# A change to a kernel

A Trainium2 kernel in raw Bass. Each change is traced through the code before it is run; then its result is given, and at the end why.

## The kernel

This version passes the check below.

~~~python
from contextlib import ExitStack
import concourse.bass as bass
from concourse import mybir
F32 = mybir.dt.float32
F32R = mybir.dt.float32r
I32 = mybir.dt.int32
ALU = mybir.AluOpType
ACTF = mybir.ActivationFunctionType
AX = mybir.AxisListType
def autoint(nc, X, table, WQ, WK, WV, WR, W1, b1, W2, b2, W3, b3, Wlin, out):
    BATCH, F = X.shape
    VOCAB = table.shape[0] // F
    D = table.shape[1]
    L = WQ.shape[0]
    H = 2
    DH = D // H
    N1, N2 = W1.shape[1], W2.shape[1]
    TB = 128
    TILES = BATCH // TB
    NP = TB // 2
    UP = 4
    C = UP * F
    UL = NP // UP
    NU = L * UL
    SL = 4
    GROUPS = NU // SL
    XC = NP * F
    FC = (F + 1) // 2
    LASTW = (F - 2 * (FC - 1)) * D
    BK = 4
    NB = FC // BK
    HF = H * F
    KR = 64 + F
    W = 512
    KC = N1 // 128
    ctx = ExitStack()
    with ctx:
        def sb(name, shape, dt=F32):
            return ctx.enter_context(nc.sbuf_tensor(name, shape, dt))
        def bank(name):
            return ctx.enter_context(nc.psum_tensor(name, [128, W], F32))
        def sem(name):
            return ctx.enter_context(nc.semaphore(name))
        ident = sb("ident", [128, 128])
        ones = sb("ones", [128, 2, DH])
        ones_c = sb("ones_c", [128, 1])
        sel_f = sb("sel_f", [40, UP, KR])
        sel = sb("sel", [40, UP * KR], F32R)
        w_in = sb("w_in", [D, 2 * L, D])
        wT = sb("wT", [D, 2 * L, D])
        w_all = sb("w_all", [128, L, 4 * 128])
        w_grp = sb("w_grp", [128, GROUPS, 4 * 128])
        w_y = sb("w_y", [128, 2 * 128])
        w_r = sb("w_r", [128, 128])
        w1 = sb("w1", [128, FC, N1])
        w2 = sb("w2", [128, KC, N2])
        b1_b = sb("b1_b", [128, N1])
        b2_b = sb("b2_b", [128, N2])
        w3_b = sb("w3_b", [128, N2])
        b3_b = sb("b3_b", [128, 1])
        wl_in = sb("wl_in", [F, 2, D])
        wl = sb("wl", [128, F])
        idx_in = sb("idx_in", [128, TILES, F], I32)
        f_off = sb("f_off", [128, F], I32)
        idx = sb("idx", [128, TILES * F], I32)
        idx_t = sb("idx_t", [128, F], I32)
        emb = sb("emb", [128, F * D])
        embT = sb("embT", [128, FC, TB])
        xs = sb("xs", [128, (L + 1) * XC])
        x_bd = sb("x_bd", [128, 2, UP, KR])
        yv = sb("yv", [128, 2, UP, HF + D])
        v_sb = sb("v_sb", [128, SL, UP, D])
        s_sb = sb("s_sb", [KR, 2, UP, HF])
        p_sb = sb("p_sb", [KR, 2, UP, H, F])
        mx = sb("mx", [HF, 2 * UP])
        mhl = sb("mhl", [40, HF], F32R)
        rden = sb("rden", [128, C])
        att = sb("att", [128, C])
        pre = sb("pre", [128, SL, C])
        prod = sb("prod", [128, NP, F])
        red = sb("red", [128, TILES * NP])
        h1 = sb("h1", [128, N1])
        h1T = sb("h1T", [128, KC, 128])
        h2 = sb("h2", [128, N2])
        h2w = sb("h2w", [128, N2])
        dnn = sb("dnn", [128, TILES])
        att_o = sb("att_o", [128, TILES])
        dnn_o = sb("dnn_o", [128, TILES])
        tot = sb("tot", [128, TILES])
        y_out = sb("y_out", [TILES, 128])
        Yb, Tb, Ob, Hb = (bank(n) for n in ("Yb", "Tb", "Ob", "Hb"))
        SV = [ctx.enter_context(nc.psum_tensor(n, [128, 2 * W], F32)) for n in ("SV0", "SV1")]
        PW = HF + D
        TRB = [Tb, Yb, SV[0]]
        def sv_view(slot, rows, lo, hi):
            return SV[slot][rows, :].rearrange("q (b w) -> q b w", w=W)[:, :, 0:2 * PW].rearrange(
                "q b (p c) -> q b p c", c=PW)[:, :, :, lo:hi]
        def sv_at(slot, p, rows, lo, hi):
            at = (p // 2) * W + (p % 2) * PW
            return SV[slot][rows, at + lo:at + hi]
        ld_w = sem("ld_w")
        ld_i = sem("ld_i")
        ld_d = sem("ld_d")
        pre_pool = sem("pre_pool")
        pre_dve = sem("pre_dve")
        pre_pe = sem("pre_pe")
        weights_ready = sem("weights_ready")
        idx_ready = sem("idx_ready")
        gathered = sem("gathered")
        tr_ps = sem("tr_ps")
        embT_ready = sem("embT_ready")
        l1_ps = sem("l1_ps")
        h1_ready = sem("h1_ready")
        h1T_ps = sem("h1T_ps")
        h1T_ready = sem("h1T_ready")
        l2_ps = sem("l2_ps")
        x0_ready = sem("x0_ready")
        h_free = sem("h_free")
        lin_free = sem("lin_free")
        idx_copied = sem("idx_copied")
        red_done = sem("red_done")
        dchain = sem("dchain")
        pe_passed = sem("pe_passed")
        pool_passed = sem("pool_passed")
        x_copied = sem("x_copied")
        w_ready = sem("w_ready")
        y_ps = sem("y_ps")
        y_ready = sem("y_ready")
        s_ps = sem("s_ps")
        s_ready = sem("s_ready")
        t_ps = sem("t_ps")
        m_ready = sem("m_ready")
        mt_ps = sem("mt_ps")
        hi_ready = sem("hi_ready")
        mhl_ready = sem("mhl_ready")
        e_ps = sem("e_ps")
        p_ready = sem("p_ready")
        o_ps = sem("o_ps")
        rden_ready = sem("rden_ready")
        att_ready = sem("att_ready")
        pre_ready = sem("pre_ready")
        x_new = sem("x_new")
        fin_pe = sem("fin_pe")
        fin_dve = sem("fin_dve")
        fin_act = sem("fin_act")
        stored = sem("stored")
        LD_W = 16 * (2 + 2 * L + 2 * L + 2)
        LD_D = 16 * 7
        block = ctx.enter_context(nc.Block())
        def each_group(eng, tile, step, last):
            for s in range(SL):
                step(tile, 0, s, 0)
            with eng.Fori(1, GROUPS) as g:
                for s in range(SL):
                    step(tile, g, s, 1)
            for s in range(SL):
                step(tile, None, s, 2)
                last(s)
        def w_count(tile, g, k):
            return (tile * GROUPS + g) * 2 + k
        def has(part, s, k):
            return (part == 0 and s - k >= 0) or part == 1 or (part == 2 and s - k < 0)
        def count(tile, g, part, s, k):
            return tile * NU + (NU if part == 2 else g * SL) + s - k + 1
        @block.sync
        def _(sp):
            sp.dma_start(idx_in[:], X.rearrange("(t p) f -> p t f", p=TB)).then_inc(ld_i, 16)
            sp.dma_start(w_in[:, 0:L, :], WQ.rearrange("l d c -> d l c")).then_inc(ld_w, 16)
            sp.dma_start(w_in[:, L:2 * L, :], WK.rearrange("l d c -> d l c")).then_inc(ld_w, 16)
            sp.wait_ge(pre_pool, 1)
            for l in range(L):
                for e in range(2):
                    lo = 64 * e
                    sp.dma_start(w_all[lo:lo + D, l, 256 + lo:256 + lo + D], WR[l]).then_inc(ld_w, 16)
                    sp.dma_start(w_all[lo:lo + D, l, 384:384 + D], WV[l]).then_inc(ld_w, 16)
            for e in range(2):
                sp.dma_start(wl_in[:, e, :], Wlin.rearrange("(f d) o -> f (d o)", f=F)).then_inc(ld_w, 16)
            sp.dma_start(w1[:, 0:FC - 1, :],
                         W1[0:(FC - 1) * 128, :].rearrange("(c p) n -> p c n", p=128)).then_inc(ld_d, 16)
            sp.dma_start(w1[0:LASTW, FC - 1, :], W1[(FC - 1) * 128:, :]).then_inc(ld_d, 16)
            sp.dma_start(w2[:], W2.rearrange("(c p) n -> p c n", p=128)).then_inc(ld_d, 16)
            sp.dma_start(b1_b[:], b1[None, :].to_broadcast([128, N1])).then_inc(ld_d, 16)
            sp.dma_start(b2_b[:], b2[None, :].to_broadcast([128, N2])).then_inc(ld_d, 16)
            sp.dma_start(w3_b[:], W3.rearrange("n o -> o n").to_broadcast([128, N2])).then_inc(ld_d, 16)
            sp.dma_start(b3_b[:], b3[None, :].to_broadcast([128, 1])).then_inc(ld_d, 16)
            sp.wait_ge(fin_act, 1)
            sp.dma_start(out.rearrange("(t p) o -> t (p o)", p=128), y_out[:]).then_inc(stored, 16)
            sp.wait_ge(stored, 16)
        @block.gpsimd
        def _(pool):
            nc.gpsimd.memset(w_all[:], 0.0).then_inc(pre_pool, 1)
            nc.gpsimd.iota(f_off[:], pattern=[[VOCAB, F]], base=0, channel_multiplier=0).then_inc(pre_pool, 1)
            nc.gpsimd.memset(ident[:], 0.0).then_inc(pre_pool, 1)
            nc.gpsimd.memset(sel_f[:], 0.0).then_inc(pre_pool, 1)
            pool.wait_ge(pre_pool, 4)
            nc.gpsimd.affine_select(out=ident[:], in_=ident[:], compare_op=ALU.not_equal, fill=1.0, base=0,
                                    pattern=[[-1, 128]], channel_multiplier=1).then_inc(pre_pool, 1)
            for part, row0 in enumerate((0, 32)):
                for e in range(2):
                    cols = sel_f[:, :, 64 * e:64 * e + F]
                    done = nc.gpsimd.affine_select(out=cols, in_=cols, compare_op=ALU.not_equal, fill=-1.0, base=-row0 - e,
                                                   pattern=[[-2, UP], [0, F]], channel_multiplier=1)
                done.then_inc(pre_pool, 1)
                if part == 0:
                    pool.wait_ge(pre_pool, 6)
            def gather():
                for f in range(F):
                    nc.gpsimd.indirect_dma_start(
                        out=emb[:, f * D:(f + 1) * D], out_offset=None, in_=table,
                        in_offset=bass.IndirectOffsetOnAxis(ap=idx_t[:, f:f + 1], axis=0),
                    ).then_inc(gathered, 16)
            pool.wait_ge(idx_ready, 1)
            nc.gpsimd.tensor_copy(idx_t[:], idx[:, 0:F]).then_inc(idx_copied, 1)
            pool.wait_ge(idx_copied, 1)
            gather()
            def lin(tile):
                pool.wait_ge(x_new, tile * NU + NU)
                nc.gpsimd.tensor_tensor(prod[:], xs[:, L * XC:(L + 1) * XC].rearrange("p (n f) -> p n f", f=F),
                                        wl[:, None, :].to_broadcast([128, NP, F]), ALU.mult).then_inc(lin_free, 1)
            with pool.Fori(0, TILES - 1) as tile:
                pool.wait_ge(tr_ps, (tile + 1) * NB)
                nc.gpsimd.tensor_copy(idx_t[:], idx[:, bass.ds((tile + 1) * F, F)]).then_inc(idx_copied, 1)
                pool.wait_ge(idx_copied, tile + 2)
                pool.sem_inc(pool_passed, 1)
                gather()
                lin(tile)
            lin(TILES - 1)
        @block.tensor
        def _(pe):
            pe.wait_ge(pre_pool, 5)
            pe.wait_ge(ld_w, LD_W)
            for k in range(2 * L):
                nc.tensor.transpose(Yb[0:D, k * D:(k + 1) * D], w_in[:, k, :], ident[0:D, 0:D])
            nc.tensor.transpose(Tb[0:128, 0:F], wl_in[:].rearrange("f e d -> f (e d)"),
                                ident[0:F, 0:F]).then_inc(pre_pe, 1)
            pe.wait_ge(pre_dve, 1)
            for l in range(L):
                for h in range(H):
                    for e in range(2):
                        last = nc.tensor.matmul([SV[1], SV[0]][h][64 * e:64 * e + D, l * D:(l + 1) * D],
                                                wT[DH * h:DH * (h + 1), l, :],
                                                wT[DH * h:DH * (h + 1), L + l, :], start=True, stop=True)
            last.then_inc(pre_pe, 1)
            def embed(tile):
                pe.wait_ge(gathered, (tile + 1) * (16 * F))
                for k in range(NB):
                    if k >= 3:
                        pe.wait_ge(embT_ready, tile * NB + (k - 2))
                    for c in range(BK):
                        n = k * BK + c
                        w = LASTW if n == FC - 1 else 128
                        last = nc.tensor.transpose(TRB[k % 3][0:w, c * 128:(c + 1) * 128],
                                                   emb[:, n * 128:n * 128 + w], ident[:])
                    last.then_inc(tr_ps, 1)
                pe.wait_ge(h_free, tile + 1)
                pe.wait_ge(embT_ready, (tile + 1) * NB)
                for n in range(FC):
                    w = LASTW if n == FC - 1 else 128
                    last = nc.tensor.matmul(Hb[:], embT[0:w, n, :], w1[0:w, n, :], start=(n == 0), stop=(n == FC - 1))
                last.then_inc(l1_ps, 1)
            def step(tile, g, s, part):
                def cnt(k):
                    return count(tile, g, part, s, k)
                if has(part, s, 3):
                    pe.wait_ge(p_ready, cnt(3))
                    pe.sem_inc(pe_passed, 1)
                elif has(part, s, 1):
                    pe.wait_ge(y_ready, cnt(1))
                    pe.sem_inc(pe_passed, 1)
                if has(part, s, 2):
                    pe.wait_ge(m_ready, cnt(2))
                    nc.tensor.transpose(Hb[0:2 * UP, 0:HF], mx[:], ident[0:HF, 0:HF]).then_inc(mt_ps, 1)
                if has(part, s, 1):
                    pe.wait_ge(x_copied, cnt(1))
                    for p in range(UP):
                        last = nc.tensor.matmul(sv_at((s - 1) % 2, p, slice(0, KR), 0, PW),
                                                x_bd[:, (s - 1) % 2, p, :], yv[:, (s - 1) % 2, p, :],
                                                start=(p % 2 == 0), stop=(p % 2 == 1), skip_group_check=True)
                    last.then_inc(s_ps, 1)
                if has(part, s, 0):
                    if s == 0:
                        pe.wait_ge(w_ready, w_count(tile, g, 1))
                    for h in range(H):
                        last = nc.tensor.matmul(Yb[:, h * C:(h + 1) * C], w_y[:, h * 128:(h + 1) * 128],
                                                xs[:, bass.ds((g * SL + s) * C, C)], start=True, stop=True)
                    last.then_inc(y_ps, 1)
                if has(part, s, 2):
                    pe.wait_ge(mhl_ready, cnt(2))
                    for p in range(UP):
                        last = nc.tensor.matmul(sv_at(s % 2, p, slice(0, KR), 0, HF), sel[:, p * KR:(p + 1) * KR],
                                                mhl[:], start=False, stop=True, skip_group_check=True)
                    last.then_inc(e_ps, 1)
                if has(part, s, 1):
                    pe.wait_ge(s_ready, cnt(1))
                    for p in range(UP):
                        last = nc.tensor.transpose(Tb[0:HF, p * 128:p * 128 + KR], s_sb[:, (s - 1) % 2, p, :],
                                                   ident[0:KR, 0:KR])
                    last.then_inc(t_ps, 1)
                if has(part, s, 3):
                    if part == 1 or has(part, s, 4):
                        pe.wait_ge(pre_ready, cnt(4))
                    if part == 1 and s < 3:
                        at = (g * SL + (s - 3)) * C
                    else:
                        at = ((NU if part == 2 else g * SL) + s - 3) * C
                    if s == 3 and part < 2:
                        pe.wait_ge(w_ready, w_count(tile, g, 2))
                    nc.tensor.matmul(Ob[:, 2 * C:3 * C], w_r[:], xs[:, bass.ds(at, C)], start=True, stop=True)
                    for e in range(2):
                        for h in range(H):
                            po = 64 * e + DH * h
                            nc.tensor.matmul(Ob[po:po + DH, C:2 * C], ones[0:KR, e, :], p_sb[:, (s - 3) % 2, :, h, :],
                                             start=True, stop=True)
                    for p in range(UP):
                        for e in range(2):
                            for h in range(H):
                                lo, po = 64 * e, 64 * e + DH * h
                                last = nc.tensor.matmul(Ob[po:po + DH, p * F:(p + 1) * F],
                                                        v_sb[lo:lo + F, (s - 3) % SL, p, DH * h:DH * (h + 1)],
                                                        p_sb[lo:lo + F, (s - 3) % 2, p, h, :],
                                                        start=True, stop=True)
                    last.then_inc(o_ps, 1)
            def tile_body(tile):
                embed(tile)
                pe.wait_ge(x0_ready, tile + 1)
                pe.sem_inc(pe_passed, 1)
                def last(s):
                    if s == 0:
                        pe.wait_ge(h1_ready, tile + 1)
                        for k in range(KC):
                            t = nc.tensor.transpose(Yb[:, k * 128:(k + 1) * 128], h1[:, k * 128:(k + 1) * 128], ident[:])
                        t.then_inc(h1T_ps, 1)
                    if s == 1:
                        pe.wait_ge(h1T_ready, tile + 1)
                        for k in range(KC):
                            t = nc.tensor.matmul(Hb[:, 0:N2], h1T[:, k, :], w2[:, k, :], start=(k == 0), stop=(k == KC - 1))
                        t.then_inc(l2_ps, 1)
                each_group(pe, tile, step, last)
            pe.wait_ge(weights_ready, 1)
            pe.wait_ge(ld_d, LD_D)
            with pe.Fori(0, TILES) as tile:
                tile_body(tile)
            pe.wait_ge(red_done, TILES)
            for t in range(TILES):
                for e in range(2):
                    lo = 64 * e
                    last = nc.tensor.matmul(Yb[lo:lo + NP, t:t + 1], red[lo:lo + D, t * NP:(t + 1) * NP],
                                            ones_c[lo:lo + D, :], start=True, stop=True)
            last.then_inc(fin_pe, 1)
            pe.wait_ge(fin_dve, 2)
            nc.tensor.transpose(Tb[0:TILES, 0:128], tot[:], ident[:]).then_inc(fin_pe, 1)
        @block.scalar
        def _(act):
            def step(tile, g, s, part):
                def cnt(k):
                    return count(tile, g, part, s, k)
                if has(part, s, 1):
                    act.wait_ge(s_ps, cnt(1))
                    nc.scalar.copy(s_sb[:, (s - 1) % 2, :, :].rearrange("q (b p) c -> q b p c", p=2),
                                   sv_view((s - 1) % 2, slice(0, KR), 0, HF)).then_inc(s_ready, 1)
                    nc.scalar.copy(v_sb[0:KR, (s - 1) % SL, :, :].rearrange("q (b p) c -> q b p c", p=2),
                                   sv_view((s - 1) % 2, slice(0, KR), HF, PW))
                if has(part, s, 0):
                    act.wait_ge(y_ps, cnt(0))
                    nc.scalar.copy(yv[:, s % 2, :, 0:HF].rearrange("q p (h f) -> q h p f", h=H),
                                   Yb[:, 0:H * C].rearrange("q (h p f) -> q h p f", h=H, p=UP)).then_inc(y_ready, 1)
                if has(part, s, 2):
                    act.wait_ge(e_ps, cnt(2))
                    nc.scalar.activation(p_sb[:, s % 2, :, :, :].rearrange("q (b p) h f -> q b p (h f)", p=2),
                                         sv_view(s % 2, slice(0, KR), 0, HF), ACTF.Exp).then_inc(p_ready, 1)
                if has(part, s, 4):
                    act.wait_ge(pre_ready, cnt(4))
                    if part == 1:
                        at = (g * SL + (s - 4 + UL)) * C
                    else:
                        at = ((NU if part == 2 else 0) + s - 4 + UL) * C
                    nc.scalar.activation(xs[:, bass.ds(at, C)], pre[:, s, :], ACTF.Relu).then_inc(x_new, 1)
            with act.Fori(0, TILES) as tile:
                for k in range(NB):
                    act.wait_ge(tr_ps, tile * NB + (k + 1))
                    src = TRB[k % 3]
                    if k == NB - 1:
                        n = BK - 1
                        nc.scalar.copy(embT[:, k * BK:k * BK + n, :].rearrange("q c b -> q (c b)"), src[:, 0:n * 128])
                        nc.scalar.copy(embT[0:LASTW, k * BK + n, :], src[0:LASTW, n * 128:W]).then_inc(embT_ready, 1)
                    else:
                        nc.scalar.copy(embT[:, k * BK:(k + 1) * BK, :].rearrange("q c b -> q (c b)"),
                                       src[:, 0:W]).then_inc(embT_ready, 1)
                act.wait_ge(lin_free, tile + 1)
                def last(s):
                    if s == 0:
                        act.wait_ge(h1T_ps, tile + 1)
                        nc.scalar.activation(h1T[:].rearrange("q k b -> q (k b)"), Yb[:], ACTF.Relu).then_inc(h1T_ready, 1)
                each_group(act, tile, step, last)
            act.wait_ge(fin_pe, 2)
            nc.scalar.activation(y_out[:], Tb[0:TILES, 0:128], ACTF.Sigmoid).then_inc(fin_act, 1)
        @block.vector
        def _(dve):
            nc.vector.memset(x_bd[:], 0.0)
            nc.vector.memset(mhl[:].bitcast(F32), 0.0)
            nc.vector.memset(ones[:], 0.0).then_inc(h_free, 1)
            dve.wait_ge(h_free, 1)
            dve.wait_ge(ld_i, 16)
            dve.wait_ge(pre_pool, 7)
            nc.vector.tensor_tensor(idx[:].rearrange("q (t f) -> q t f", f=F), idx_in[:],
                                    f_off[:, None, :].to_broadcast([128, TILES, F]), ALU.add).then_inc(idx_ready, 1)
            nc.vector.memset(ones_c[:], 1.0)
            for e in range(2):
                nc.vector.memset(ones[64 * e:64 * e + 32, e, :], 1.0)
                nc.vector.memset(ones[64 * e + 32:64 * e + F, e, :], 1.0)
            nc.vector.tensor_copy(sel[:], sel_f[:].rearrange("q p j -> q (p j)")).then_inc(lin_free, 1)
            dve.wait_ge(pre_pe, 1)
            nc.vector.tensor_copy(wl[:], Tb[:, 0:F])
            nc.vector.tensor_copy(wT[:].rearrange("q k d -> q (k d)"), Yb[0:D, 0:2 * L * D]).then_inc(pre_dve, 1)
            dve.wait_ge(pre_pe, 2)
            for e in range(2):
                lo = 64 * e
                for h in range(H):
                    last = nc.vector.tensor_copy(
                        w_all[lo:lo + D, :, h * 128 + lo:h * 128 + lo + D],
                        [SV[1], SV[0]][h][lo:lo + D, 0:L * D].rearrange("q (l d) -> q l d", l=L))
            last.then_inc(dchain, 1)
            dve.wait_ge(dchain, 1)
            for l in range(L):
                n = GROUPS // L
                last = nc.vector.tensor_copy(w_grp[:, l * n:(l + 1) * n, :],
                                             w_all[:, l:l + 1, :].to_broadcast([128, n, 512]))
            last.then_inc(weights_ready, 1)
            dve.wait_ge(weights_ready, 1)
            dve.wait_ge(ld_d, LD_D)
            def step(tile, g, s, part):
                def cnt(k):
                    return count(tile, g, part, s, k)
                if has(part, s, 4):
                    dve.wait_ge(o_ps, cnt(4))
                if part < 2:
                    if s == 0:
                        nc.vector.tensor_copy(w_y[:], w_grp[:, bass.ds(g, 1), 0:256].rearrange(
                            "q g c -> q (g c)")).then_inc(w_ready, 1)
                    if s == 3:
                        nc.vector.tensor_copy(w_r[:], w_grp[:, bass.ds(g, 1), 256:384].rearrange(
                            "q g c -> q (g c)")).then_inc(w_ready, 1)
                if has(part, s, 2):
                    dve.wait_ge(mt_ps, cnt(2))
                    nc.vector.tensor_copy(mhl[0:2 * UP, :], Hb[0:2 * UP, 0:HF]).then_inc(hi_ready, 1)
                    dve.wait_ge(hi_ready, cnt(2))
                    nc.vector.tensor_tensor(mhl[32:32 + 2 * UP, :], Hb[0:2 * UP, 0:HF],
                                            mhl[0:2 * UP, :].bitcast(F32), ALU.subtract).then_inc(mhl_ready, 1)
                if part < 2:
                    if s < 2:
                        nc.vector.tensor_copy(yv[:, s, :, HF:HF + D],
                                              w_grp[:, bass.ds(g, 1), 384:384 + D].to_broadcast([128, UP, D]))
                    for e in range(2):
                        lo = 64 * e
                        done = nc.vector.tensor_copy(x_bd[lo:lo + D, s % 2, :, lo:lo + F],
                                                     xs[lo:lo + D, bass.ds((g * SL + s) * C, C)].rearrange("q (p f) -> q p f", p=UP))
                    done.then_inc(x_copied, 1)
                if has(part, s, 4):
                    nc.vector.reciprocal(rden[:], Ob[:, C:2 * C]).then_inc(rden_ready, 1)
                    dve.wait_ge(rden_ready, cnt(4))
                    nc.vector.tensor_tensor(att[:], Ob[:, 0:C], rden[:], ALU.mult).then_inc(att_ready, 1)
                    dve.wait_ge(att_ready, cnt(4))
                    nc.vector.tensor_tensor(pre[:, s, :], Ob[:, 2 * C:3 * C], att[:], ALU.add).then_inc(pre_ready, 1)
                if has(part, s, 1):
                    dve.wait_ge(t_ps, cnt(1))
                    nc.vector.tensor_reduce(mx[:], Tb[0:HF, :].rearrange("q (n j) -> q n j", j=64)[:, :, 0:F],
                                            AX.X, ALU.max).then_inc(m_ready, 1)
            with dve.Fori(0, TILES) as tile:
                for k in range(NB):
                    dve.wait_ge(embT_ready, tile * NB + (k + 1))
                    for e in range(2):
                        for odd in range(2):
                            n = BK - 1 if odd and k == NB - 1 else BK
                            src = embT[64 * odd:64 * odd + D, k * BK:k * BK + n, NP * e:NP * (e + 1)]
                            dst = xs[64 * e:64 * e + D, 0:XC].rearrange("q (p f) -> q f p", f=F)
                            f0 = 2 * BK * k + odd
                            last = nc.vector.tensor_copy(dst[:, f0:f0 + 2 * (n - 1) + 1:2, :], src)
                last.then_inc(x0_ready, 1)
                dve.wait_ge(x0_ready, tile + 1)
                dve.wait_ge(l1_ps, tile + 1)
                nc.vector.tensor_tensor(h1[:], Hb[:], b1_b[:], ALU.add).then_inc(h1_ready, 1)
                def last_steps(s):
                    if s == 1:
                        dve.wait_ge(l2_ps, tile + 1)
                        nc.vector.tensor_tensor(h2[:], Hb[:, 0:N2], b2_b[:], ALU.add).then_inc(h_free, 1)
                        dve.wait_ge(h_free, tile + 2)
                        nc.vector.scalar_tensor_tensor(out=h2w[:], in0=h2[:], scalar=0.0, in1=w3_b[:],
                                                       op0=ALU.max, op1=ALU.mult).then_inc(dchain, 1)
                        dve.wait_ge(dchain, tile * 2 + 2)
                        nc.vector.tensor_reduce(dnn[:, bass.ds(tile, 1)], h2w[:], AX.X, ALU.add).then_inc(dchain, 1)
                each_group(dve, tile, step, last_steps)
                dve.wait_ge(lin_free, tile + 2)
                nc.vector.tensor_reduce(red[:, bass.ds(tile * NP, NP)], prod[:], AX.X, ALU.add).then_inc(red_done, 1)
            dve.wait_ge(fin_pe, 1)
            nc.vector.tensor_scalar(att_o[:], Yb[:, 0:TILES], 0.0, None, ALU.max)
            nc.vector.tensor_scalar(dnn_o[:], dnn[:], b3_b[:, 0:1], 0.0, ALU.add, ALU.max).then_inc(fin_dve, 1)
            dve.wait_ge(fin_dve, 1)
            nc.vector.tensor_tensor(tot[:], att_o[:], dnn_o[:], ALU.add).then_inc(fin_dve, 1)
_INS = ["r_X", "L0_rec_emb_table", "L0_rec_WQ", "L0_rec_WK", "L0_rec_WV", "L0_rec_WR", "L0_rec_W1", "L0_rec_b1",
        "L0_rec_W2", "L0_rec_b2", "L0_rec_W3", "L0_rec_b3", "L0_rec_Wlin"]
def kernel(**inputs):
    import numpy as np
    import concourse.bacc as bacc
    from concourse.bass_utils import run_bass_kernel_spmd
    nc = bacc.Bacc("TRN2", target_bir_lowering=False, num_devices=1)
    arrays, args = {}, []
    for name in _INS:
        a = np.ascontiguousarray(inputs[name])
        arrays[name] = a
        args.append(nc.dram_tensor(name, a.shape, mybir.dt.from_np(a.dtype), kind="ExternalInput").ap())
    out = nc.dram_tensor("y", (inputs["r_X"].shape[0], 1), F32, kind="ExternalOutput").ap()
    autoint(nc, *args, out)
    r = run_bass_kernel_spmd(nc, [arrays], core_ids=[0])
    return r.results[0]["y"]
~~~

## The check

Each version is built for the chip and then run in the instruction-level simulator with its race detector on. The run must end, and the outputs must be finite and agree with the reference within bounds. A version can fail by a data race, a semaphore race, a deadlock, NaN or inf, wrong values, a read of memory that it has not written, or a refusal by the build. The simulator fills memory that was never written with NaN and refuses most reads of bytes that still belong to an earlier tile. The race detector takes semaphore waits and drains, with what follows from them, as order. Queue order serves between TensorE's matmuls and transposes, except in the row-tile case below; on another engine it does not order a compute instruction's write after an earlier compute instruction's read, whatever the distance. It also counts as data races, when nothing orders them, two engines on one PSUM bank and 32-partition quadrant, reads included; two matmuls from different row tiles of one tiling mode into one bank and quadrant; and two Pool instructions in which different Q7 cores both read or both write the same 16 partitions, the cores being counted from each operand's start partition. A wait on an engine's compute instruction covers its earlier compute instructions. Most reads of SBUF or PSUM bytes last written under another tensor's name are refused, padding included.

## Change 1, to the kernel above

~~~diff
--- before.py
+++ after.py
@@ -134,6 +134,7 @@
         hi_ready = sem("hi_ready")
         mhl_ready = sem("mhl_ready")
         e_ps = sem("e_ps")
+        den_ps = sem("den_ps")
         p_ready = sem("p_ready")
         o_ps = sem("o_ps")
         rden_ready = sem("rden_ready")
@@ -242,6 +243,7 @@
                                                 wT[DH * h:DH * (h + 1), L + l, :], start=True, stop=True)
             last.then_inc(pre_pe, 1)
             def embed(tile):
+                pe.wait_ge(h_free, tile + 1)
                 pe.wait_ge(gathered, (tile + 1) * (16 * F))
                 for k in range(NB):
                     if k >= 3:
@@ -252,7 +254,6 @@
                         last = nc.tensor.transpose(TRB[k % 3][0:w, c * 128:(c + 1) * 128],
                                                    emb[:, n * 128:n * 128 + w], ident[:])
                     last.then_inc(tr_ps, 1)
-                pe.wait_ge(h_free, tile + 1)
                 pe.wait_ge(embT_ready, (tile + 1) * NB)
                 for n in range(FC):
                     w = LASTW if n == FC - 1 else 128
@@ -269,7 +270,7 @@
                     pe.sem_inc(pe_passed, 1)
                 if has(part, s, 2):
                     pe.wait_ge(m_ready, cnt(2))
-                    nc.tensor.transpose(Hb[0:2 * UP, 0:HF], mx[:], ident[0:HF, 0:HF]).then_inc(mt_ps, 1)
+                    nc.tensor.transpose(Yb[0:2 * UP, 2 * C:2 * C + HF], mx[:], ident[0:HF, 0:HF]).then_inc(mt_ps, 1)
                 if has(part, s, 1):
                     pe.wait_ge(x_copied, cnt(1))
                     for p in range(UP):
@@ -277,6 +278,9 @@
                                                 x_bd[:, (s - 1) % 2, p, :], yv[:, (s - 1) % 2, p, :],
                                                 start=(p % 2 == 0), stop=(p % 2 == 1), skip_group_check=True)
                     last.then_inc(s_ps, 1)
+                if has(part, s, 2):
+                    pe.wait_ge(mhl_ready, cnt(2))
+                    pe.sem_inc(pe_passed, 1)
                 if has(part, s, 0):
                     if s == 0:
                         pe.wait_ge(w_ready, w_count(tile, g, 1))
@@ -285,7 +289,6 @@
                                                 xs[:, bass.ds((g * SL + s) * C, C)], start=True, stop=True)
                     last.then_inc(y_ps, 1)
                 if has(part, s, 2):
-                    pe.wait_ge(mhl_ready, cnt(2))
                     for p in range(UP):
                         last = nc.tensor.matmul(sv_at(s % 2, p, slice(0, KR), 0, HF), sel[:, p * KR:(p + 1) * KR],
                                                 mhl[:], start=False, stop=True, skip_group_check=True)
@@ -305,12 +308,13 @@
                         at = ((NU if part == 2 else g * SL) + s - 3) * C
                     if s == 3 and part < 2:
                         pe.wait_ge(w_ready, w_count(tile, g, 2))
-                    nc.tensor.matmul(Ob[:, 2 * C:3 * C], w_r[:], xs[:, bass.ds(at, C)], start=True, stop=True)
                     for e in range(2):
                         for h in range(H):
                             po = 64 * e + DH * h
-                            nc.tensor.matmul(Ob[po:po + DH, C:2 * C], ones[0:KR, e, :], p_sb[:, (s - 3) % 2, :, h, :],
-                                             start=True, stop=True)
+                            last = nc.tensor.matmul(Hb[po:po + DH, 0:C], ones[0:KR, e, :], p_sb[:, (s - 3) % 2, :, h, :],
+                                                    start=True, stop=True)
+                    last.then_inc(den_ps, 1)
+                    nc.tensor.matmul(Ob[:, C:2 * C], w_r[:], xs[:, bass.ds(at, C)], start=True, stop=True)
                     for p in range(UP):
                         for e in range(2):
                             for h in range(H):
@@ -333,7 +337,7 @@
                     if s == 1:
                         pe.wait_ge(h1T_ready, tile + 1)
                         for k in range(KC):
-                            t = nc.tensor.matmul(Hb[:, 0:N2], h1T[:, k, :], w2[:, k, :], start=(k == 0), stop=(k == KC - 1))
+                            t = nc.tensor.matmul(Tb[:, 0:N2], h1T[:, k, :], w2[:, k, :], start=(k == 0), stop=(k == KC - 1))
                         t.then_inc(l2_ps, 1)
                 each_group(pe, tile, step, last)
             pe.wait_ge(weights_ready, 1)
@@ -433,38 +437,41 @@
                     return count(tile, g, part, s, k)
                 if has(part, s, 4):
                     dve.wait_ge(o_ps, cnt(4))
+                if has(part, s, 2):
+                    dve.wait_ge(mt_ps, cnt(2))
+                    nc.vector.tensor_copy(mhl[0:2 * UP, :], Yb[0:2 * UP, 2 * C:2 * C + HF]).then_inc(hi_ready, 1)
+                    dve.wait_ge(hi_ready, cnt(2))
+                    nc.vector.tensor_tensor(mhl[32:32 + 2 * UP, :], Yb[0:2 * UP, 2 * C:2 * C + HF],
+                                            mhl[0:2 * UP, :].bitcast(F32), ALU.subtract).then_inc(mhl_ready, 1)
+                if part < 2 and s == 0:
+                    nc.vector.tensor_copy(w_y[:], w_grp[:, bass.ds(g, 1), 0:256].rearrange(
+                        "q g c -> q (g c)")).then_inc(w_ready, 1)
+                if has(part, s, 4):
+                    dve.wait_ge(rden_ready, cnt(4))
+                    nc.vector.tensor_tensor(att[:], Ob[:, 0:C], rden[:], ALU.mult).then_inc(att_ready, 1)
                 if part < 2:
-                    if s == 0:
-                        nc.vector.tensor_copy(w_y[:], w_grp[:, bass.ds(g, 1), 0:256].rearrange(
-                            "q g c -> q (g c)")).then_inc(w_ready, 1)
                     if s == 3:
                         nc.vector.tensor_copy(w_r[:], w_grp[:, bass.ds(g, 1), 256:384].rearrange(
                             "q g c -> q (g c)")).then_inc(w_ready, 1)
-                if has(part, s, 2):
-                    dve.wait_ge(mt_ps, cnt(2))
-                    nc.vector.tensor_copy(mhl[0:2 * UP, :], Hb[0:2 * UP, 0:HF]).then_inc(hi_ready, 1)
-                    dve.wait_ge(hi_ready, cnt(2))
-                    nc.vector.tensor_tensor(mhl[32:32 + 2 * UP, :], Hb[0:2 * UP, 0:HF],
-                                            mhl[0:2 * UP, :].bitcast(F32), ALU.subtract).then_inc(mhl_ready, 1)
-                if part < 2:
                     if s < 2:
                         nc.vector.tensor_copy(yv[:, s, :, HF:HF + D],
                                               w_grp[:, bass.ds(g, 1), 384:384 + D].to_broadcast([128, UP, D]))
+                if has(part, s, 4):
+                    dve.wait_ge(att_ready, cnt(4))
+                    nc.vector.tensor_tensor(pre[:, s, :], Ob[:, C:2 * C], att[:], ALU.add).then_inc(pre_ready, 1)
+                if part < 2:
                     for e in range(2):
                         lo = 64 * e
                         done = nc.vector.tensor_copy(x_bd[lo:lo + D, s % 2, :, lo:lo + F],
                                                      xs[lo:lo + D, bass.ds((g * SL + s) * C, C)].rearrange("q (p f) -> q p f", p=UP))
                     done.then_inc(x_copied, 1)
-                if has(part, s, 4):
-                    nc.vector.reciprocal(rden[:], Ob[:, C:2 * C]).then_inc(rden_ready, 1)
-                    dve.wait_ge(rden_ready, cnt(4))
-                    nc.vector.tensor_tensor(att[:], Ob[:, 0:C], rden[:], ALU.mult).then_inc(att_ready, 1)
-                    dve.wait_ge(att_ready, cnt(4))
-                    nc.vector.tensor_tensor(pre[:, s, :], Ob[:, 2 * C:3 * C], att[:], ALU.add).then_inc(pre_ready, 1)
                 if has(part, s, 1):
                     dve.wait_ge(t_ps, cnt(1))
                     nc.vector.tensor_reduce(mx[:], Tb[0:HF, :].rearrange("q (n j) -> q n j", j=64)[:, :, 0:F],
                                             AX.X, ALU.max).then_inc(m_ready, 1)
+                if has(part, s, 3):
+                    dve.wait_ge(den_ps, cnt(3))
+                    nc.vector.reciprocal(rden[:], Hb[:, 0:C]).then_inc(rden_ready, 1)
             with dve.Fori(0, TILES) as tile:
                 for k in range(NB):
                     dve.wait_ge(embT_ready, tile * NB + (k + 1))
@@ -482,7 +489,7 @@
                 def last_steps(s):
                     if s == 1:
                         dve.wait_ge(l2_ps, tile + 1)
-                        nc.vector.tensor_tensor(h2[:], Hb[:, 0:N2], b2_b[:], ALU.add).then_inc(h_free, 1)
+                        nc.vector.tensor_tensor(h2[:], Tb[:, 0:N2], b2_b[:], ALU.add).then_inc(h_free, 1)
                         dve.wait_ge(h_free, tile + 2)
                         nc.vector.scalar_tensor_tensor(out=h2w[:], in0=h2[:], scalar=0.0, in1=w3_b[:],
                                                        op0=ALU.max, op1=ALU.mult).then_inc(dchain, 1)
~~~

### Trace

1. The diff, hunk by hunk.
- New semaphore `den_ps`.
- `embed`: `pe.wait_ge(h_free, tile + 1)` moves from before the l1 matmuls to the top.
- PE `step`: the `mx` transpose goes from `Hb[0:2 * UP, 0:HF]` to `Yb[0:2 * UP, 2 * C:2 * C + HF]`.
- PE `step`: the `mhl_ready` wait moves before the y matmuls, with a `pe_passed` increment, and leaves the place before the `sel` matmuls.
- PE `step`: denominators move from Ob to `Hb[.., 0:C]`, incrementing `den_ps`; the `w_r` product moves to `Ob[:, C:2 * C]`, after them.
- PE `last(1)`: the l2 matmuls write Tb instead of Hb.
- DVE `step`: reordered. `mhl` comes first, reading Yb; then `w_y`, att, `w_r`/yv, pre, `x_bd`, `mx`, and a reciprocal of `Hb[:, 0:C]` one step earlier (offset 3).
- DVE `last_steps(1)`: h2 reads Tb.

2. Sizes. Two fields fill 128 columns of `emb`, so D=64. F comes from inputs not printed; the `ones` memset needs 32 < F ≤ 64, and the passing kernel's 3C = 12F ≤ 512 gives F ≤ 42. New Yb extent: 2C+HF = 8F+2F = 10F ≤ 420 columns, inside the bank. Hb 0:C and Ob C:2C fit too. All new operands are TensorE writes to PSUM or DVE reads of one PSUM input each, so legal.

3. `h_free` at the top of `embed`. It starts at 1 from the `ones` memset; the tile t `last_steps(1)` raises it to t+2. Embed of tile t+1 needs t+2, incremented before that embed. No cycle. It now also protects Tb: embed's transposes into `TRB[0]`=Tb follow the h2 read. Closed by `.then_inc(h_free, 1)` on that read.

4. Does the added `mhl_ready` wait deadlock with y? At step s DVE needs `o_ps` cnt(4) (PE step s-1), then `mt_ps` cnt(2) (PE step s, just before), and then increments `mhl_ready`. None of these needs y of step s. `w_y` at s=0 follows on DVE, and PE waits for it after `mhl_ready`. No cycle.

5. Denominators. PE at step s waits `pre_ready` cnt(4), which DVE gives mid-step s after `o_ps` cnt(4) from PE step s-1. PE then increments `den_ps`, on which the DVE's end-of-step reciprocal waits. Next step: `rden_ready` cnt(4) precedes att. No cycle. `rden` is rewritten after att completes, since `dve.wait_ge(att_ready, cnt(4))` stands between. Hb is rewritten at PE step s+1 after `pre_ready` from DVE step s+1, which comes after the reciprocal of step s. At part 0, s=3 there is no such wait, but `m_ready` cnt(2) comes from DVE after it read Hb for h1. Closed.

6. Hb across tiles. The last reciprocal is at part 2, s=2, after `h_free` was raised. Can l1 of the next tile overwrite Hb first? PE waits `embT_ready`; ACT makes those copies after its part 2, s=3 `pre_ready` wait, and that pre follows the reciprocal on DVE. Closed by `embT_ready` transitively.

7. Tb for l2. PE writes it in `last(1)`, after step 1 waited `m_ready` cnt(2) for unit NU-1, the last `mx` reduce from Tb (DVE part 2, s=0). Steps 1 to 3 of part 2 make no offset-1 transposes. Closed.

8. Ob. att and pre finish before PE rewrites it: `pre_ready` cnt(4) precedes the `w_r` matmul, except at part 0, s=3, where `m_ready` cnt(2) comes from DVE after the preceding tile's att and pre. The `w_r` buffer at s=3 is rewritten after `o_ps` cnt(4) of step 2; at part 0 the preceding tile's last `o_ps` was waited at part 2, s=3. Closed.

9. Yb in the middle trips. ACT reads `Yb[:, 0:H * C]` for unit s-1 at its step s-1. PE at step s writes the `mx` transpose into the same bank, partitions 0 to 7. With offset 3 present, PE first waits `p_ready` cnt(3), the Exp of unit s-3; ACT issues this Exp at step s-1, after the yv copy, and a wait on an engine's compute instruction covers its earlier compute instructions. At part 0, s=2 the wait is `y_ready` cnt(1) itself. Ordered. The DVE reads of Yb end with `mhl_ready`, waited before y is written; ACT's read then follows `y_ps`. Closed for parts 0 and 1.

10. Yb at the end of a tile. After part 2, s=0, PE `last(0)` writes `nc.tensor.transpose(Yb[:, k * 128:(k + 1) * 128], h1...)` and increments `h1T_ps`. Is Yb free there? The unit NU-2 `mhl` reads were waited in step 0 by `mhl_ready`, and ACT's y read of unit NU-1 is covered by `p_ready` at the top. Yes.

ACT in its `last(0)` waits `h1T_ps` and reads the whole bank: `nc.scalar.activation(h1T..., Yb[:], ACTF.Relu).then_inc(h1T_ready, 1)`.

11. PE now enters part 2, s=1. `has(2, 1, 2)` is 1-2 < 0, true, so the new `nc.tensor.transpose(Yb[0:2 * UP, 2 * C:2 * C + HF], mx[:], ...)` runs there for unit NU-1. Which wait puts it after ACT's read of Yb?
- `p_ready` cnt(3) = NU+1-3+1 = NU-1 in tile 0: the Exp of zero-based unit NU-2. ACT issues it inside part 2, s=0, before `last(0)`. It does not cover the later Relu.
- `m_ready` cnt(2) = NU: the DVE reduce at part 2, s=0. It waits `t_ps`, from PE transposes that follow ACT's `s_ready`, again before the Relu.
- The DVE's other waits in that step (`o_ps`, `mt_ps`, `hi_ready`, `rden_ready`, `att_ready`, `den_ps`) do not involve `h1T_ready`.
- `pe.wait_ge(h1T_ready, tile + 1)` stands in `last(1)`, after the whole of step 1.

So no chain leads from the Relu to this transpose. Before the change this transpose went to Hb.

12. Consequence. ACT reads Yb on all partitions and columns 0:512 while PE may write partitions 0 to 7, columns 8F to 10F. That is the same bytes, a write after an unordered read. It is also one bank and quadrant touched by two engines; the Trainium skill's PSUM page says hardware neither arbitrates nor stalls there and raises `PSUM_COLLISION`. The missing order holds for every tile; tile 0 meets it first.

13. Remaining places. `mhl` is overwritten after `mt_ps`, which follows the preceding step's `sel` matmuls on PE. `x_bd` and the DVE's yv rewrites keep `o_ps` cnt(4), or `mt_ps` cnt(2) for `x_bd` at part 0, s=2 and 3; at part 0, s=0 and 1 they rest on the preceding tile's `t_ps` wait at part 2, s=0. Embed's Yb transposes of the next tile follow `h1T_ready` and the last `mhl_ready`. No other fault appears.

14. Weighing: the new waits form no cycle, and operands and counts hold. The unordered pair in step 11 is structural, independent of timing, so a detector that works from semaphore order should report it at the end of the first tile. The forecast is a data race on Yb between ACT's `h1T` Relu and PE's `mx` transpose at part 2, s=1.

Verdict before the run: it fails with a data race (chance of passing: 4 in 100).

### Result

The version failed with a data race.

~~~text
PsumBankConflict: PSUM bank conflict (core 0): Activation READ(Yb) and the earlier PE WRITE(Yb) both use PSUM bank 0, partitions 0-31, and nothing orders them: the earlier instruction is PE instruction #1745 and engine Activation is only synchronized with PE instructions through #1744.
Prior Instruction I-881 :  PE Matmult wait:S[m_ready]>=R[PE_tmp_831] out=[dt.float32@Yb_set+312:[[512, 8], [1, 78]]] in=[dt.float32@ident_set:[[128, 78], [1, 78]], dt.float32@mx_set:[[8, 78], [1, 8]]] start_tensor_calc=True stop_tensor_calc=True is_transpose=True tile_size=(128, 32) tile_position=(0, 0)  update:S[mt_ps]++1
Current Instruction I-1147 : ACT Activation wait:S[h1T_ps]>=R[Activation_tmp_1006] out=[dt.float32@h1T_set:[[512, 128], [1, 512]]] in=[dt.float32@Yb_set:[[512, 128], [1, 512]], 0, 1, 0] func=ActivationFunctionType.Relu  update:S[h1T_ready]++1
~~~

## Trying a fix

Step 11 of the trace already found this fault. PE #1745, I-881, is the moved `mx` transpose into Yb at part 2, s=1, and I-1147 is ACT's whole-bank `h1T` Relu. The Relu's `h1T_ready` must be awaited before step 1, hence in `last(0)`; no other step transposes `mx` after an unfinished Relu.

~~~diff
--- before.py
+++ after.py
@@ -335,6 +335,6 @@
                             t = nc.tensor.transpose(Yb[:, k * 128:(k + 1) * 128], h1[:, k * 128:(k + 1) * 128], ident[:])
                         t.then_inc(h1T_ps, 1)
+                        pe.wait_ge(h1T_ready, tile + 1)
                     if s == 1:
-                        pe.wait_ge(h1T_ready, tile + 1)
                         for k in range(KC):
                             t = nc.tensor.matmul(Tb[:, 0:N2], h1T[:, k, :], w2[:, k, :], start=(k == 0), stop=(k == KC - 1))
~~~

PE now starts step 1 only after the Relu has read Yb, so the transpose and the DVE's `mhl` reads follow it. ACT needs only `h1T_ps` and what PE issued by part 2, s=0; its `pre_ready` wait rests on DVE work fed by those steps, so no cycle forms. The count stays one per tile. The l2 matmuls remain behind the same wait. The residual risk is a hidden conflict in Tb or Hb across tiles, though their waits appear complete. Chance of passing: 88 in 100.

The patched version passed the check.

The run bears out that moving `pe.wait_ge(h1T_ready, tile + 1)` into `last(0)` cures the fault and forms no cycle; the patched version was not run on a chip. The order is no more than needed: at part 2, s=1 the `mx` transpose is PE's first TensorE instruction. Change 1 stays whole; given up is the overlap of the Relu with step 1's TensorE work. By the code, the h1 transposes and Relu could instead come after step 1, since steps 2 and 3 of part 2 transpose no `mx`.

## Why change 1 failed

The rule that decides the case is stated by the message and by the Trainium skill's PSUM page: two engines on one bank and quadrant need an order. Before change 1 the `mx` transpose went to Hb, which kept it apart from the Relu's read of Yb, so waiting in `last(1)` was early enough.

By these two accesses a chip could go wrong in two ways (not run). If the two accesses meet in time, the page gives `PSUM_COLLISION` and wrong read data. If the transpose lands before the Relu has read those bytes, the Relu takes `mx` values in place of `h1` values even without a collision.

The trace in hindsight. Step 11 decided it, and it holds: both waits ahead of the transpose stem from work before the Relu. Step 12's bytes agree with the message: offset 312 is 8F, so F is 39, and the write spans 78 columns. The message reports ACT's read against the earlier PE write, the pair step 12 described from the other side. Steps 4 and 5, no deadlock in the new waits, are supported by the patched version, which keeps those lines; so are the closures for Ob and the middle trips of Yb. No second fault was named.

To carry over. When a recurring PSUM write moves into another bank, list every other user of that bank and quadrant, in the pipeline's drain steps too, and find for each pair of engines the wait that orders their accesses, reads included. A wait that covers only the write before the other engine's read is not enough.
